# A change to a kernel

A Trainium2 kernel in raw Bass. Each change is traced through the code before it is run; then its result is given, and at the end why.

## The inputs

From the reference program:

~~~python
kernel_name = 'mk_adaln_ffn_d2_seqx_r4_6b55d6'
~~~

The reference program's inputs, by name, type and shape:

~~~text
x: float32 [16, 256, 512]
cond_2048: float32 [16, 512]
L0_cond_rms_weight: float32 [512]
L0_cond_Wk: float32 [512, 512]
L0_cond_Wo: float32 [512, 512]
L0_cond_ln_gamma: float32 [512]
L0_cond_ln_beta: float32 [512]
L0_ffn_w1: float32 [2048, 512]
L0_ffn_w2: float32 [2048, 512]
L0_ffn_w3: float32 [512, 2048]
L1_ffn_Wr: float32 [512, 8]
L1_ffn_We: float32 [8, 512, 512]
L1_ffn_be: float32 [8, 512]
~~~

## The kernel

This version passes the check below. Parts that the changes do not touch are left out, as marked.

~~~python
from contextlib import ExitStack
import concourse.bass as bass
from concourse import mybir
F32 = mybir.dt.float32
F32R = mybir.dt.float32r
BF16 = mybir.dt.bfloat16
I16 = mybir.dt.int16
I32 = mybir.dt.int32
U32 = mybir.dt.uint32
ALU = mybir.AluOpType
ACT = mybir.ActivationFunctionType
AX = mybir.AxisListType
P = 128
QD = 32
NQ = P // QD
# ... lines 16 to 18 left out
def adaln_ffn_moe(nc, x, cond, taps, rms_w, WkT, WoT, gamma, beta, w1T, w2T, w3T, Wr, We, be, out):
    B, S, D = x.shape
    FF = w1T.shape[1]
    E = We.shape[0]
    K = taps.shape[1]
    TOK = B * S
    NT = TOK // P
    TB = S // P
    BLK = 8
    NBLK = B * BLK
    KD = D // P
# ... lines 30 to 32 left out
    NI = D // NQ
    OB = 16
    CB = S // OB
    NCB = B * CB
    HB2 = NCB // 2
    NJ = D // 64
    BH = B // 2
    GI = 4
    NG = 64 // GI
    PADW = 3 * OB
    KEEP = 12
    RING = 8
    WCOUNT = float(D * FF)
    NK = 2 * NT
    MT = NK - 2 + E - 1
    UN = 4
# ... lines 49 to 55 stand in the diff
    CC = NK // 4
    assert K == OB and QD == 2 * OB and NCB == 2 * P and NT % RING == 0 and GI % 4 == 0
    assert S // BLK == QD and TB == 2 and KD == NQ and NBLK == P and K <= QD and D == CH
    assert NJ * OB == P and K * E == P and CB == OB and BH * CB == P
    ctx = ExitStack()
    with ctx:
        def sem(name):
            return ctx.enter_context(nc.semaphore(name))
        def dram(name, shape):
            return nc.dram_tensor(name, shape, F32, kind="Internal").ap()
        proj_d = dram("proj_scratch", (B, D))
        taps_d = dram("taps_scratch", (D, PADW))
        x1_d = out.rearrange("b s d -> (b s) d")
        z_d = nc.dram_tensor("z_scratch", (TOK + 1, ZW), I32, kind="Internal").ap()
# ... lines 70 to 72 left out
        def place(name, at, shape, dt=F32):
            n = 4 if dt in (F32, F32R) else 2
            size = n
            for s in shape[1:]:
                size *= s
            assert at >= 0 and at + size // 4 <= words, (name, at, size, words)
            return nc.alloc_sbuf_tensor_at(name, list(shape), dt, offset=base + 4 * at)
# ... lines 80 to 82 left out
        NI = D // NJ
        XW = place("XW", a_x, [P, 2, NI, CB + 1, BH])
        assert a_x + (NI + IL) * (CB + 1) * BH <= a_w12
# ... lines 86 to 88 left out
        a_bd = a_x + 2 * (CB + 1) * BH * NI
        BD = place("BD", a_bd, [P, NI, NJ, 2, OB])
        IA, IB, IC = (a_w3 - a_bd) // (2 * P), (a_T - a_bd) // (2 * P), (a_T + RING * D - a_bd) // (2 * P)
        assert (IA, IB, IC) == (28, 44, 60)
        a = a_bd + NI * 2 * P
        ST = [place(f"ST{i}", a - 4 * 2 * P + i * D, [P, CB // 2, NI]) for i in range(2)]
        GS = place("GS", a, [P, CB, BH, OB])
        V = place("V", a + BH * S, [P, KD, K, E])
        a_v = a + BH * S
# ... lines 98 to 108 left out
        assert OB * ZP <= (CB + 1) * BH * NI
        a_s = a_h + 4 * FF
        assert a + 2 * FF <= a_s
        Y = [place(f"Y{i}", a_s + D * i, [P, D]) for i in range(3)]
        QT = [QT0, place("QT1", a_s + D * 3, [P, KF, P], BF16)]
        PJ = [place(f"PJ{i}", a_s + D * (5 + i), [P, D]) for i in range(2)]
        X1 = [place(f"X1{i}", a_s + D * 8 + D // 2 * 5 + 2 * D + D * i, [P, D]) for i in range(2)]
        X1T = place("X1T", a_s + D * 7, [P, KD, P])
        JUNK = place("JUNK", a_s + D * 8, [P, D], BF16)
        WkS = place("WkS", a_s, [P, KD, D])
        WoS = place("WoS", a_s + KD * D, [P, KD, D])
        a = a_s + 8 * D
        Iy = [place(f"Iy{i}", a + D // 2 * (1 + i), [P, D], I16) for i in range(2)]
        Qy = [place(f"Qy{i}", a + D // 2 * (1 + i), [P, D], BF16) for i in range(2)]
        QyT = [place(f"QyT{i}", a + D // 2 * (3 + i), [P, KD, P], BF16) for i in range(2)]
# ... lines 124 to 130 stand in the diff
        a += 2 * D + FF // 2
        TZ = place("TZ", a, [P, KD, PADW])
        WRT = place("WRT", a + KD * PADW, [P, KD, E])
        SELK = place("SELK", a + KD * PADW + KD * E, [P, E])
        STEP = place("STEP", a + KD * PADW + KD * E + E, [1, E])
        LG0 = place("LG0", a + KD * PADW + KD * E + 2 * E, [P, P])
        assert KD * E + 2 * E + P <= KD * PADW
        a += KD * 2 * PADW
        IDF = place("IDF", a, [P, P])
        IDB = place("IDB", a + P, [P, P], BF16)
        sm = place("sm", a + P + P // 2, [P, 112])
        R = place("R", a_w3, [P, D])
        RT = place("RT", a_w3 + D, [P, KD, P])
        RW = place("RW", a_w3 + 2 * D, [P, D])
# ... lines 145 to 149 left out
        JUNKW = place("JUNKW", a_s + D * 3, [P, FF], BF16)
# ... lines 151 to 154 left out
        MSK = place("MSK", a_w3 + 7 * D + 3 * P, [P, B])
        AMX = place("AMX", a_w3 + 7 * D + 3 * P + B, [P, B])
        DOT, KSS, KRS, SCO, ATC = (sm[:, 64 + i:65 + i] for i in range(5))
        GMX, GSM = sm[0:1, 70:70 + B], EROW[:, 2 * P:2 * P + B]
# ... lines 159 to 173 left out
        NH = 2
        WPART = place("WPART", a_w3 + 7 * D + 3 * P + 2 * B + KD * B, [P, 12])
        NEXP = KD * D
# ... lines 177 to 184 left out
        BEB = place("BEB", 2 * (where[1] + 1) * NEXP, [P, E, D])
# ... lines 186 to 188 left out
        AOH = [place(f"AOH{i}", a_v - BH * S + CC * P // 2 * i, [P, P, CC], BF16) for i in range(2)]
# ... lines 190 to 220 left out
        assert a + MW + MT * UN + 16 <= a_s + 8 * D
        LG, L2, OH1, OH2, CAND, IOE = (place(n, a_s + 8 * D + NR * i, [P, NT, E]) for i, n in
                                       enumerate(("LG", "L2", "OH1", "OH2", "CAND", "IOE")))
        SA = LG
        GE = place("GE", a_s + 8 * D + 4 * NR, [1, MT, E])
        assert MT * E <= 2 * NR + 2 * NT
        a = a_s + 8 * D
# ... lines 228 to 234 left out
        assert a + 56 + UN * E <= a_s + 8 * D + 2 * NR
        a = a_s + 8 * D + 6 * NR
# ... lines 237 to 241 left out
        CUM = place("CUM", a_s + 8 * D + NR, [P, E, NT], BF16)
# ... lines 243 to 261 left out
        assert a <= a_s + 8 * D + 5 * (D // 2) + 2 * D + FF // 2
# ... lines 263 to 276 left out
        st_in, xw_copied, xw_v = [sem(f"st_in{i}") for i in range(2)], sem("xw_copied"), sem("xw_v")
        z_out, z_free = sem("z_out"), sem("z_free")
# ... lines 279 to 293 left out
        g_done, u_done, silu_done, hm_done = (sem(n) for n in ("g_done", "u_done", "silu_done", "hm_done"))
# ... lines 295 to 297 left out
        hint_done, qh_done, down_done, x1_done = (sem(n) for n in ("hint_done", "qh_done", "down_done", "x1_done"))
        bd_zero, bd_zero_v = sem("bd_zero"), sem("bd_zero_v")
        bd_in = [sem(f"bd_in{i}") for i in range(3)]
        conv_done, z_done = sem("conv_done"), sem("z_done")
        route_v, route_e = sem("route_v"), sem("route_e")
# ... lines 303 to 307 left out
        wh_done, w_low, be_in = sem("wh_done"), sem("w_low"), sem("be_in")
# ... lines 309 to 317 left out
        PIECES = [(0, 4), (4, 12), (12, IA), (IA, IB), (IB, IC), (IC, NI)]
        LATE_XW = 2 * (B - 2)
        def group(r):
            return r % NG
        def z_rows(h):
            return bass.AP(z_d.tensor, h * BH * S * ZW, [[OB * ZW, P], [ZW, OB], [1, ZW]])
        def piece_of(g):
            return next(i for i, (first, end) in enumerate(PIECES) if first <= GI * g < end)
# ... lines 326 to 349 left out
        def over(t, first, n):
            return t[:, first:first + n].rearrange("p (o n) -> p o n", o=1).broadcast_to([P, CC, n])
# ... lines 352 to 357 left out
        def _(sp):
# ... lines 359 to 366 left out
            sp.dma_start(RW[:], bass.AP(rms_w.tensor, 0, [[0, P], [1, D]])).then_inc(att_in, 16)
            sp.dma_start(QB[:], bass.AP(cond.tensor, D, [[0, P], [1, D]])).then_inc(att_in, 16)
# ... lines 369 to 371 left out
            sp.dma_start(GAM[:], bass.AP(gamma.tensor, 0, [[0, P], [1, D]])).then_inc(norm_in, 16)
            sp.dma_start(BET[:], bass.AP(beta.tensor, 0, [[0, P], [1, D]])).then_inc(norm_in, 16)
# ... lines 374 to 383 left out
            sp.dma_start(bass.AP(z_d.tensor, TOK * ZW, [[8, D // 8], [1, 8]]), TZ[0:D // 8, 0, 0:8].bitcast(I32)).then_inc(ext_in, 16)
            sp.dma_start(bass.AP(z_d.tensor, TOK * ZW + D, [[2, 1], [1, 2]]), TZ[0:1, 0, 0:2].bitcast(I32)).then_inc(ext_in, 16)
# ... lines 386 to 388 left out
            sp.dma_start(proj_d, PROJ[0:B, :]).then_inc(proj_out, 16)
# ... lines 390 to 392 left out
            def load_pj(b):
                if b >= 3:
                    sp.wait_ge(sum_done, TB * (b - 2))
                sp.dma_start(PJ[b % 2][:], bass.AP(proj_d.tensor, b * D, [[0, P], [1, D]])).then_inc(pj_in[b % 2], 16)
            def store_x1(n):
                sp.wait_ge(x1_done, n + 1)
                sp.dma_start(x1_d[n * P:n * P + P, :], X1[n % 2][:]).then_inc(x1_out[n % 2], 16)
            def load_xr(n):
                if n < KEEP + RING:
                    sp.wait_ge(w_tern, 12)
                else:
                    sp.wait_ge(x1_done, n - RING + 1)
                sp.dma_start(XR[:, n % RING, :], x.rearrange("b s d -> (b s) d")[n * P:n * P + P, :]).then_inc(x_in[n % RING], 16)
            def stage_xw(i):
                b, c = i // 2, i % 2
                for t in range(TB):
                    sp.wait_ge(x1_out[t], 16 * b + 16)
                if i >= 2:
                    sp.wait_ge(xw_copied, i - 1)
# ... lines 412 to 417 stand in the diff
                             bass.AP(x1_d.tensor, BH * S * D + IL, [[NI, P], [OB * D, (BH - 2) * CB], [1, NI - IL]])).then_inc(st_in[0], 16)
            def stage_last(b):
# ... lines 420 to 426 stand in the diff
                for j in range(NJ):
                    sp.dma_start(BD[j:P:NJ, first:end, j, :, :].rearrange("p i a o -> p i (a o)"),
                                 bass.AP(taps_d.tensor, (j * NI + first) * PADW, [[1, OB], [PADW, end - first], [1, 2 * OB]])) \
                        .then_inc(bd_in[i % 3], 16)
            def store_g(n):
                b, tt = n // TB, n % TB
                if n == 0:
                    sp.wait_ge(ext_in, 48)
                sp.wait_ge(g_read, n + 1)
                sp.dma_start(bass.AP(g_d.tensor, K - 1 + b * (S + OB) + tt * P,
                                        [[E * PITCH - 1, K], [PITCH, E], [1, P]]), GT[n % 2][:]).then_inc(g_out[n % 2], 16)
            def load_gs(b):
                for t in range(TB):
                    sp.wait_ge(g_out[t], 16 * b + 16)
                if b == BH:
                    sp.wait_ge(route_e, 1)
                sp.dma_start(GS[:, :, b % BH, :],
                             bass.AP(g_d.tensor, b * (S + OB), [[PITCH, P], [OB, CB], [1, OB]])).then_inc(gs_in, 16)
            def turn_y(n):
                sp.wait_ge(yqt_done, n + 1)
                if n >= 2:
                    sp.wait_ge(u_done, NH * (n - 1))
                sp.dma_start_transpose(QyT[n % 2][:], Qy[n % 2][:]).then_inc(qyt_in[n % 2], 16)
            def turn_h(n, h):
                k = KF // 2
                sp.wait_ge(qh_done, NH * n + h + 1)
                if n >= 2:
                    sp.wait_ge(down_done, n - 1)
                sp.dma_start_transpose(QT[n % 2][:, k * h:k * h + k, :], Qh[:, P * k * h:P * k * h + P * k]) \
                    .then_inc(qt_in[h][n % 2], 16)
            load_pj(1)
            load_pj(2)
            for c in range(1, 4):
                load_w3(c)
            sp.dma_start(bass.AP(g_d.tensor, 0, [[PITCH, P], [S + OB, B], [1, OB]]),
# ... lines 462 to 475 stand in the diff
                    store_x1(s - 3)
# ... lines 477 to 482 stand in the diff
                    load_xr(s + 5)
                if 4 <= s < NT:
                    stage_xw(s - 4)
                if tile(s - 4) and s - 4 < NT - 1:
                    store_g(s - 4)
# ... lines 488 to 498 stand in the diff
            sp.wait_ge(bd_zero_v, 3)
            sp.wait_ge(bd_in[0], 16 * NJ)
            load_bd(3)
            load_gs(B - 1)
            stage_last(B - 1)
            sp.wait_ge(bd_zero, 6)
            sp.wait_ge(bd_zero_v, 4)
            sp.wait_ge(bd_in[1], 16 * NJ)
            load_bd(4)
# ... lines 508 to 519 stand in the diff
            sp.wait_ge(conv_done, NG + 7)
            load_expert(0)
# ... lines 522 to 528 stand in the diff
            halves = [sp.value_load(FLAG[0:1, m:m + 1], min_val=16, max_val=32) for m in range(LATE)]
            for half in halves:
                sp.wait_ge(z_out, half)
                sp.sem_inc(z_free, 1)
            sp.wait_ge(conv_done, NG + 15)
            load_expert(3)
# ... lines 535 to 542 stand in the diff
            sp.wait_ge(acc_in, 16)
            def rows_of(m, i, _):
                if m == 1:
                    sp.wait_ge(first_done, 2)
                if 0 < m < UN:
                    sp.wait_ge(landed, sp.value_load(BEF4[0:1, m:m + 1], min_val=1, max_val=m + 1))
                if m >= UN:
                    counts = [sp.value_load(BEF[0:1, m, j:j + 1], min_val=16, max_val=scattered(0, MT)) for j in range(UN)]
                    for j, count in enumerate(counts):
                        sp.wait_ge(y_out[j], count)
                sp.sem_inc(rows_free, 1)
            over_slots(rows_of)
            for i in range(UN):
                sp.wait_ge(y_out[i], scattered(i, MT))
            sp.wait_ge(acc_done, 2 * E)
            sp.dma_start(bass.AP(out.tensor, ND * D, [[OB * D, CB], [S * D, BH], [1, D]]), ACC[:]).then_inc(out_done, 16)
            sp.wait_ge(out_done, 16)
        @block.gpsimd
        def _(pool):
# ... lines 562 to 572 left out
            pool.affine_select(out=MSK[:], in_=ONES[:, 0:B], compare_op=ALU.is_ge, fill=0.0, base=0,
                               pattern=[[-BLK, B]], channel_multiplier=1).then_inc(const, 1)
# ... lines 575 to 577 left out
            pool.affine_select(out=MSK[:], in_=MSK[:], compare_op=ALU.is_ge, fill=0.0, base=BLK - 1,
                               pattern=[[BLK, B]], channel_multiplier=-1)
# ... lines 580 to 620 left out
            def y_units(n):
                t = n % 2
                pool.wait_ge(w_step, 8)
                if n >= 2:
                    pool.wait_ge(silu_done, NH * (n - 1))
# ... lines 626 to 629 left out
            def h_scales(n):
                t = n % 2
                pool.wait_ge(hsq_done, NH * (n + 1))
# ... lines 633 to 636 left out
                pool.wait_ge(hmc_done, NH * (n + 1))
# ... lines 638 to 649 left out
            def taps_by_router():
                pool.wait_ge(w_tern, 12)
                pool.wait_ge(taps_in, 32)
                for k in range(KD):
                    i = pool.tensor_tensor(V[:, k], TZ[:, k, OB:2 * OB].rearrange("p (u o) -> p u o", o=1).broadcast_to([P, K, E]),
                                           WRT[:, k, :].rearrange("p (o e) -> p o e", o=1).broadcast_to([P, K, E]), ALU.mult)
                i.then_inc(v_done, 1)
            def stage(s):
                if s <= 0:
                    return
                if s == NT:
                    pool.wait_ge(u_done, NH * NT)
                if tile(s - 1):
                    h_scales(s - 1)
# ... lines 664 to 669 stand in the diff
                    pool.memset(BD[:, IC:NI], 0.0).then_inc(bd_zero, 1)
                if tile(s + 3):
                    rstd(s + 3)
                if tile(s + 2):
                    y_scales(s + 2)
                    y_units(s + 2)
                if tile(s + 4):
                    token_sum(s + 4)
                if s == 2:
                    taps_by_router()
                if s == 4:
                    pool.memset(XW[:, 0, :, 0, :], 0.0).then_inc(bd_zero, 1)
                if s == 18:
                    pool.wait_ge(x1_done, KEEP)
                    pool.memset(XW[:, 1, 0:IL, 0, :], 0.0).then_inc(bd_zero, 1)
# ... lines 685 to 698 left out
            pool.wait_ge(down_done, NT)
            pool.memset(BD[:, IA + 8:IB], 0.0).then_inc(bd_zero, 1)
            pool.wait_ge(x1_done, NT)
            pool.memset(BD[:, IB + 8:IC], 0.0).then_inc(bd_zero, 1)
            for t in range(TB):
                pool.wait_ge(x1_out[t], 16 * B)
            pool.wait_ge(x1t_done, NT)
            pool.iota(IOE[:].bitcast(I32), pattern=[[0, NT], [1, E]], base=0, channel_multiplier=0).then_inc(route_p, 1)
            pool.iota(IOS[:], pattern=[[1, P]], base=0, channel_multiplier=0).then_inc(route_p, 1)
            pool.iota(PIDI[:], pattern=[[0, 1]], base=0, channel_multiplier=1).then_inc(route_p, 1)
            pool.memset(ONB[:], 1.0).then_inc(route_p, 1)
            pool.memset(TRI[:], -1.0).then_inc(route_p, 1)
            pool.wait_ge(route_p, 5)
            pool.affine_select(out=TRI[:], in_=TRI[:], compare_op=ALU.is_ge, fill=0.0, base=0,
                               pattern=[[-1, P]], channel_multiplier=1).then_inc(route_p, 1)
            pool.memset(STEP[:], -1.0).then_inc(route_p, 1)
            pool.wait_ge(route_p, 7)
            pool.memset(STEP[:, 0:1], 4.0)
            pool.memset(STEP[:, 1:2], -3.0)
            pool.memset(STEP[:, 2:3], 1.0)
            pool.memset(STEP[:, 3:4], -3.0)
# ... lines 720 to 725 stand in the diff
                if m >= UZ:
                    pool.wait_ge(gate_done, m - UZ + 1)
                if m < LATE:
                    pool.wait_ge(z_free, m + 1)
                if m == LATE:
                    pool.wait_ge(z_out, 32)
                pool.indirect_dma_start(ZR[m % UZ][:, 0:ZW].bitcast(I32), None, z_d, bass.IndirectOffsetOnAxis(IDG[:, m:m + 1].bitcast(U32), 0)) \
                    .then_inc(zr_in[m % UZ], 16)
            def scatter(m):
                if m == 0:
                    pool.wait_ge(slots_done, 3)
                pool.wait_ge(ys_done, m + 1)
                pool.wait_ge(rows_free, m + 1)
                pool.indirect_dma_start(x1_d, bass.IndirectOffsetOnAxis(IDS[:, m:m + 1].bitcast(U32), 0), YS[m % UN][:], None,
# ... lines 740 to 747 left out
        def _(act):
# ... lines 749 to 769 left out
            nc.scalar.copy(PROJ[0:B, :], bank[4][0:B, :]).then_inc(proj_ev, 1)
# ... lines 771 to 783 left out
            def silu(n, c):
                p = NH * n + c
# ... lines 786 to 791 left out
            def cast_h(n, h):
                half = slice(FF // 2 * h, FF // 2 * h + FF // 2)
                act.wait_ge(hint_done, n + 1)
                nc.scalar.copy(Qh[:, half], Ih[:, half]).then_inc(qh_done, 1)
            def square_h(n, c):
                half = slice(FF // 2 * c, FF // 2 * c + FF // 2)
                act.wait_ge(hm_done, NH * n + c + 1)
# ... lines 799 to 802 left out
            def copy_x1t(n):
                act.wait_ge(x1t_done, n + 1)
                if n:
                    act.wait_ge(g_prod, n)
                nc.scalar.copy(X1T[:].rearrange("p k m -> p (k m)"), X1P).then_inc(x1t_read, 1)
            def copy_g(n):
                act.wait_ge(g_prod, n + 1)
                if n >= 2:
                    act.wait_ge(g_out[n % 2], 16 * (n // 2))
                nc.scalar.copy(GT[n % 2][:], GP7).then_inc(g_read, 1)
            def copy_xw(i):
                b, c = i // 2, i % 2
                rows = NI if b < BH else IL
                act.wait_ge(st_in[c], 16 * (i // 2 + 1))
                nc.scalar.copy(XW[:, b // BH, 0:rows, 1 + CB // 2 * c:1 + CB // 2 * (c + 1), b % BH],
# ... lines 818 to 821 left out
            def stage(s):
# ... lines 823 to 832 left out
                if tile(s - 3) and s <= NT:
                    copy_x1t(s - 3)
# ... lines 835 to 840 left out
                if tile(s - 3) and s <= NT:
                    copy_g(s - 3)
# ... lines 843 to 848 left out
                if 0 <= s - 5 < LATE_XW:
# ... lines 850 to 865 left out
            def evict(r):
                h, i = r // NG, GI * group(r)
                act.wait_ge(conv_done, r + 1)
                if r == 0:
                    act.wait_ge(down_done, NT - 1)
                    for half in range(2):
                        act.wait_ge(qt_in[half][(NT - 1) % 2], 16 * (NT // 2))
                nc.scalar.copy(ZS[h][:, :, 0:D].rearrange("p s (j i) -> p s j i", j=NJ)[:, :, :, i:i + GI],
                               bank[r % 4].rearrange("p (i j o) -> p o j i", i=GI, j=NJ)[:, ::-1]).then_inc(z_done, 1)
            def numbers(q):
                act.wait_ge(boh_done, 2 * q + 1)
                if q >= 2:
                    act.wait_ge(tab_done, q - 1)
                for c in range(listed(q)):
                    i = nc.scalar.activation(BOH[q % 2][:, c, 0, :], BOX[q % 2][:, c, :], ACT.Copy, scale=float(c + 1 + CC * (q // 2)))
                    if c % 4 == 3 or c == listed(q) - 1:
                        i.then_inc(num_done, 1)
# ... lines 883 to 894 stand in the diff
                    copy_g(NT - 1)
                    act.wait_ge(g_read, NT)
                    nc.scalar.dma_start(bass.AP(g_d.tensor, K - 1 + (B - 1) * (S + OB) + (TB - 1) * P,
                                                [[E * PITCH - 1, K], [PITCH, E], [1, P]]), GT[(NT - 1) % 2][:]).then_inc(g_out[(NT - 1) % 2], 16)
                if r == 8:
                    copy_lg(1)
                if r == 10:
                    act.wait_ge(route_v, 4)
                    nc.scalar.copy(ION[:], IOSB[:].rearrange("p (m o) -> p m o", o=1).broadcast_to([P, P, CC])).then_inc(route_e, 1)
                if r == 12:
                    act.wait_ge(route_v, VM2)
                    nc.scalar.activation(EX[:], M2[:], ACT.Exp).then_inc(route_e, 1)
                if r == 18:
                    act.wait_ge(zdt_done, 1)
# ... lines 909 to 911 left out
                if r in (27, 29):
                    high((r - 27) // 2)
            act.wait_ge(z_out, 16)
            act.wait_ge(gates_in, 2)
            act.wait_ge(z_done, 2 * NG)
            nc.scalar.dma_start(z_rows(1), ZS[1][:, :, 0:ZW].bitcast(I32)).then_inc(z_out, 16)
            def z_high(m, i):
                t = i % 2
                act.wait_ge(trz_done, m + 1)
                if m >= 2:
                    act.wait_ge(exp_done, m - 1)
                nc.scalar.copy(ZH[t][:].rearrange("p k m -> p (k m)"), bank[4 + t]).then_inc(zh_done, 1)
            z_high(0, 0)
            high(2)
            def slot(m, i, _):
                if m + 1 < MT and m + 1 != LATE:
# ... lines 928 to 935 stand in the diff
                if m + 1 == LATE:
                    z_high(m + 1, (i + 1) % UN)
            over_slots(slot)
        @block.vector
        def _(dve):
            def weight_abs(w, c):
                dve.wait_ge(w_in[w][c], 16)
                nc.vector.tensor_reduce(WPART[:, 4 * w + c:4 * w + c + 1], (stage0, stage1)[w][:, c, :], AX.X, ALU.add,
                                        apply_absolute_value=True).then_inc(w_absv, 1)
            def mean(w):
                dve.wait_ge(w_tot, w + 1)
                nc.vector.tensor_reduce(WSUM[w], bank[6][:, 4 * w:4 * w + 4], AX.X, ALU.add).then_inc(w_step, 1)
                dve.wait_ge(w_step, 4 * w + 1)
# ... lines 949 to 989 left out
            nc.vector.tensor_tensor(er, row, GMX.rearrange("o (b k) -> o b k", k=1).broadcast_to([1, B, BLK]),
# ... lines 991 to 996 left out
            nc.vector.tensor_tensor(ROWS[:].rearrange("o (b k) -> o b k", k=BLK), ee,
                                    GMX.rearrange("o (b k) -> o b k", k=1).broadcast_to([1, B, BLK]),
# ... lines 999 to 1042 left out
            def h_mul(n, c):
                p, half = NH * n + c, slice(FF // 2 * c, FF // 2 * c + FF // 2)
                dve.wait_ge(u_done, p + 1)
                dve.wait_ge(silu_done, p + 1)
                if n >= 2:
                    dve.wait_ge(hsq_done, NH * (n - 1))
                nc.vector.tensor_tensor(H[n % 2][:, half], SG[c][:], UP[c].rearrange("p a c -> p (a c)"), ALU.mult) \
                    .then_inc(hm_done, 1)
            def h_max(n, c):
                half = slice(FF // 2 * c, FF // 2 * c + FF // 2)
                dve.wait_ge(hm_done, NH * n + c + 1)
                nc.vector.tensor_reduce(HMC[n % 2][:, c:c + 1], H[n % 2][:, half], AX.X, ALU.max,
                                        apply_absolute_value=True).then_inc(hmc_done, 1)
            def h_quant(n):
# ... lines 1057 to 1060 left out
                nc.vector.tensor_scalar(Ih[:], H[n % 2][:], HQ[n % 2], QMAX, ALU.mult, ALU.min).then_inc(hint_done, 1)
            def x1_add(n):
                t = n % 2
                dve.wait_ge(down_done, n + 1)
# ... lines 1065 to 1070 left out
            def copy_last(b):
                dve.wait_ge(st_in[1], 16 * (LATE_XW // 2 + 1 + b - (B - 2)))
                nc.vector.tensor_copy(XW[:, 1, :, 1:1 + CB, b % BH], STB[:].rearrange("p k i -> p i k")).then_inc(xw_v, 1)
            WORK = {1: [(2, 2), (2, 3)]}
            def stage(s):
# ... lines 1076 to 1083 left out
                    y_max(s + 2)
                if tile(s - 1):
                    h_quant(s - 1)
                if tile(s):
                    h_mul(s, 0)
                    h_max(s, 0)
                for w, c in WORK.get(s, ()):
                    ternary(w, c)
                if tile(s + 3):
                    norm(s + 3)
                if tile(s):
                    h_mul(s, 1)
                    h_max(s, 1)
                if tile(s + 2):
# ... lines 1098 to 1107 stand in the diff
                    dve.wait_ge(const, 8)
                    nc.vector.tensor_reduce(SELK[:], IDF[:].rearrange("p (k e) -> p e k", e=E), AX.X, ALU.add).then_inc(const, 1)
            first_sum(0)
            stats(0)
            center(0)
            first_sum(1)
            stats(1)
            norm(0)
            y_max(0)
            center(1)
            norm(1)
            y_max(1)
            mean(1)
            y_quant(0)
# ... lines 1122 to 1142 left out
            nc.vector.memset(BD[:, IA:IA + 8], 0.0).then_inc(bd_zero_v, 1)
            nc.vector.memset(BD[:, IB:IB + 8], 0.0).then_inc(bd_zero_v, 1)
            for t in range(TB):
                dve.wait_ge(x1_out[t], 16 * B)
# ... lines 1147 to 1151 left out
            def low(e):
                dve.wait_ge(wh_done, e + 1)
                nc.vector.tensor_tensor(W2[:, where[e], 1], WRAW[e][:], W2[:, where[e], 0].bitcast(F32), ALU.subtract).then_inc(w_low, 1)
# ... lines 1155 to 1172 left out
            copy_last(B - 1)
# ... lines 1174 to 1208 left out
            v(nc.vector.scalar_tensor_tensor(out=upto[:], in0=STA.rearrange("p (o e) -> p o e", o=1).broadcast_to([P, NT, E]),
                                             scalar=float(P), in1=bank[4][:, 0:NR].rearrange("p (e n) -> p n e", n=NT),
                                             op0=ALU.mult, op1=ALU.add))
            for k, oh in enumerate((OH1, OH2)):
                v(nc.vector.tensor_tensor(CAND[:], oh[:], upto[:], ALU.mult))
                v(nc.vector.tensor_reduce(POS[:, NT * k:NT * k + NT], CAND[:], AX.X, ALU.add))
            v(nc.vector.tensor_scalar(MTI[:], POS[:], 1.0 / P, 0.5 / P - 0.5, ALU.mult, ALU.add))
            nc.vector.tensor_copy(MTB[:], MTI[:])
            v(nc.vector.scalar_tensor_tensor(out=SLB[:], in0=MTI[:], scalar=-float(P), in1=POS[:], op0=ALU.mult, op1=ALU.add))
            gates(1)
            dve.wait_ge(route_e, 3)
            dve.wait_ge(conv_done, NG + 3)
            for q in range(NK // CC):
                h = q % 2
# ... lines 1223 to 1228 stand in the diff
                nc.vector.tensor_tensor(AOH[h][:], ION[:], columns(SLB, q, P), ALU.is_equal).then_inc(oh_done, 1)
                if q == 1:
                    dve.wait_ge(zdh_done, 1)
                    nc.vector.tensor_tensor(ZDL[:].rearrange("p k m -> p (k m)"), bank[6],
                                            ZDH[:].rearrange("p k m -> p (k m)").bitcast(F32), ALU.subtract).then_inc(zdl_done, 1)
            v(nc.vector.tensor_tensor(GE[:], IOSF[0:1, 0:MT].rearrange("p (m o) -> p m o", o=1).broadcast_to([1, MT, E]),
                                      END[0:1, :].rearrange("p (o e) -> p o e", o=1).broadcast_to([1, MT, E]), ALU.is_ge))
            dve.wait_ge(route_p, 8)
            v(nc.vector.scalar_tensor_tensor(out=HEND[:], in0=STA[0:1, :], scalar=float(P),
                                             in1=bank[5][0:1, CH // 2:CH // 2 + NR].rearrange("p (e n) -> p e n", n=NT)[:, :, OB - 1],
                                             op0=ALU.mult, op1=ALU.add))
            v(nc.vector.memset(HSTEP[:], 0.0))
            v(nc.vector.tensor_tensor(HSTEP[:, 0:E - 1], HEND[:, 1:E], HEND[:, 0:E - 1], ALU.subtract))
            v(nc.vector.tensor_tensor(HSUM[:], GE[:, 0:UN, :], HSTEP[:].rearrange("p (o e) -> p o e", o=1).broadcast_to([1, UN, E]), ALU.mult))
# ... lines 1243 to 1263 left out
            v(nc.vector.tensor_scalar(IDS[:], PART, 1.0 / BH, 0.5 / BH - 0.5, ALU.mult, ALU.add))
            v(nc.vector.tensor_scalar(half, PART, 1.0 / P, 0.5 / P - 0.5, ALU.mult, ALU.add))
            v(nc.vector.tensor_scalar(TTOK[:], half, float(P - OB), None, ALU.mult))
            v(nc.vector.scalar_tensor_tensor(out=TTOK[:], in0=IDS[:], scalar=1.0 - OB * BH, in1=TTOK[:], op0=ALU.mult, op1=ALU.add))
# ... lines 1268 to 1270 left out
            low(0)
# ... lines 1272 to 1288 left out
            def acc_expert(e):
                n = e
                if n == 0:
                    dve.wait_ge(acc_in, 16)
                else:
                    dve.wait_ge(acc_done, n)
                dve.wait_ge(dense_done, n + 1)
                nc.vector.scalar_tensor_tensor(out=ACC[:], in0=bank[6 + n % 2], scalar=GD[:, e:e + 1], in1=ACC[:],
                                               op0=ALU.mult, op1=ALU.add).then_inc(acc_done, 1)
            def acc_bias(e):
                dve.wait_ge(acc_done, E + e)
                nc.vector.scalar_tensor_tensor(out=ACC[:], in0=BEB[:, e, :], scalar=GD[:, e:e + 1], in1=ACC[:],
                                               op0=ALU.mult, op1=ALU.add).then_inc(acc_done, 1)
            def z_low(m, i):
                t, zr = i % 2, ZR[m % UZ]
                dve.wait_ge(zh_done, m + 1)
                if m >= 2:
                    dve.wait_ge(exp_done, m - 1)
                nc.vector.tensor_tensor(ZL[t][:].rearrange("p k m -> p (k m)"), bank[4 + t],
                                        ZH[t][:].rearrange("p k m -> p (k m)").bitcast(F32), ALU.subtract).then_inc(zl_done, 1)
                nc.vector.tensor_scalar(SG2[i][:], KSL[:, m:m + 1], zr[:, D + 1:D + 2], zr[:, D:D + 1],
                                        ALU.mult, ALU.add).then_inc(gate_done, 1)
            z_low(0, 0)
            low(1)
# ... lines 1313 to 1325 stand in the diff
                    nc.vector.sem_inc(landed, 1)
                nc.vector.tensor_tensor(YS[i][:], bank[i], BEB[:, bass.ds(e, 1), :].rearrange("p o d -> p (o d)"),
                                        ALU.add).then_inc(bank_read, 1)
                if m == 0:
                    dve.wait_ge(turned, 1)
# ... lines 1331 to 1339 stand in the diff
                elif 0 <= m - 2 * E < E:
                    acc_bias(m - 2 * E)
            over_slots(slot, lambda m, n: registers(TEXP[0:1, m:n], mybir.EngineType.DVE, 0, E - 1))
        @block.tensor
        def _(pe):
            def weight_total(w):
                pe.wait_ge(w_abs, (2, 5, 9)[w])
                pe.wait_ge(w_absv, (2, 3, 3)[w])
                if w:
                    pe.wait_ge(w_step, 4 * w - 3)
                nc.tensor.matmul(bank[6][:, 4 * w:4 * w + 4], ONES[:], WPART[:, 4 * w:4 * w + 4],
                                 start=True, stop=True).then_inc(w_tot, 1)
            pe.wait_ge(const, 8)
            for c in range(NT // NQ):
# ... lines 1354 to 1385 left out
            nc.tensor.matmul(bank[4][0:B, :], AMX[:], RWO[:], start=True, stop=True).then_inc(proj_pe, 1)
            weight_total(1)
            def up(n, c):
                t, p = n % 2, NH * n + c
# ... lines 1390 to 1412 left out
                i.then_inc(u_done, 1)
            def down(n):
# ... lines 1415 to 1421 left out
                i.then_inc(down_done, 1)
# ... lines 1423 to 1439 left out
            def pick(h):
                pe.wait_ge(const, 9)
                pe.wait_ge(gs_in, 16 * BH * (h + 1))
                pe.wait_ge(g_read, NT if h else 20)
                for o in range(OB):
                    i = nc.tensor.matmul(LP[:, E * o:E * o + E], GS[:, :, :, o].rearrange("p k b -> p (k b)"), SELK[:],
                                         start=True, stop=True)
                i.then_inc(pre_done, 1)
            def conv(r):
                h, g = r // NG, group(r)
                if r == 0:
                    pe.wait_ge(xw_copied, 2 * BH)
                    pe.wait_ge(bd_zero, 1)
                    pe.wait_ge(silu_done, NH * NT)
                if r == 2:
# ... lines 1455 to 1462 stand in the diff
                    pe.wait_ge(z_done, r - 3)
                for i in range(GI):
                    for part in range(2):
                        rows = XW[:, h, GI * g + i, 1 - part:1 - part + CB, :].rearrange("p k b -> p (k b)")
                        x = nc.tensor.matmul(bank[r % 4][:, P * i:P * i + P], rows, BD[:, GI * g + i, :, 1 - part, :],
                                             start=(part == 0), stop=(part == 1))
                x.then_inc(conv_done, 1)
            def stage(s):
                if tile(s):
                    if s == 1:
                        weight_total(2)
                    up(s, 0)
                    if tile(s - 3):
# ... lines 1476 to 1532 left out
            def dense(n, first=0, last=KD):
                e = n
                pe.wait_ge(w_low, n + 1)
                if n == 0:
                    pe.wait_ge(zdl_done, 1)
                if n == 2:
                    pe.wait_ge(first_done, 2)
                if n >= 2:
                    pe.wait_ge(acc_done, n - 1)
                for k in range(first, last):
                    for j, (zz, part) in enumerate(((ZDH, 0), (ZDH, 1), (ZDL, 0))):
                        x = nc.tensor.matmul(bank[6 + n % 2], zz[:, k, :], W2[:, where[e], part, k, :],
                                             start=(k == 0 and j == 0), stop=(k == KD - 1 and j == 2))
                if last == KD:
                    x.then_inc(dense_done, 1)
# ... lines 1548 to 1555 left out
            dense(0)
            def slot(m, i, q):
                if m == 0:
                    pe.wait_ge(first_done, 1)
                if m + 1 < MT and m + 1 != LATE:
                    turn_r(m + 1, (i + 1) % UN)
                pe.wait_ge(zl_done, m + 1)
                if m < E:
                    pe.wait_ge(w_low, m + 1)
                if m < UN:
                    pe.wait_ge(z_done, 2 * NG - UN + 1 + m)
                for k in range(KD):
                    for n, (zz, part) in enumerate(((ZH, 0), (ZH, 1), (ZL, 0))):
                        x = nc.tensor.matmul(bank[i], zz[i % 2][:, k, :], W2[:, bass.ds(q, 1), part, k, :].rearrange("p o d -> p (o d)"),
                                             start=(k == 0 and n == 0), stop=(k == KD - 1 and n == 2))
                x.then_inc(exp_done, 1)
                if m == 0:
                    pe.wait_ge(acc_done, 1)
# ... lines 1574 to 1582 stand in the diff
            over_slots(slot, lambda m, n: registers(TPLC[0:1, m:n], mybir.EngineType.PE, 0, 10))
def kernel(**inputs):
    import numpy as np
    import concourse.bacc as bacc
    from concourse.bass_utils import run_bass_kernel_spmd
    arrays = {
        "x": inputs["x"],
        "cond": inputs["cond_2048"],
        "taps": np.asarray(inputs["cond_2048"]).T,
        "rms_w": inputs["L0_cond_rms_weight"],
        "WkT": np.asarray(inputs["L0_cond_Wk"]).T,
        "WoT": np.asarray(inputs["L0_cond_Wo"]).T,
        "gamma": inputs["L0_cond_ln_gamma"],
        "beta": inputs["L0_cond_ln_beta"],
# ... lines 1597 to 1601 left out
        "be": inputs["L1_ffn_be"],
# ... lines 1603 to 1613 left out
~~~

## The check

Each version is built for the chip and then run in the instruction-level simulator with its race detector on. The run must end, and the outputs must be finite and agree with the reference within bounds. A version can fail by a data race, a semaphore race, a deadlock, NaN or inf, wrong values, a read of memory that it has not written, or a refusal by the build. The simulator fills memory that was never written with NaN and refuses most reads of bytes that still belong to an earlier tile.

## Change 1, to the kernel above

~~~diff
--- before.py
+++ after.py
@@ -49,7 +49,7 @@
     UZ = 7
     ZW = D + 2
     ZP = D + 8
-    LATE = 3
+    LATE = 2
     IL = 56
     PITCH = B * (S + OB)
     ND = OB - 1
@@ -124,7 +124,7 @@
         a += D // 2 * 5
         GAM = place("GAM", a, [P, D])
         BET = place("BET", a + D, [P, D])
-        STL = place("STL", a - 4 * (D // 2), [P, BH - 2, CB, NI - IL])
+        STL = place("STL", a_s + 3 * D, [P, BH - 2, CB, NI - IL])
         STB = place("STB", a_s + 5 * D, [P, CB, NI])
         TMP = place("TMP", a + 2 * D, [P, FF], I16)
         TMPB = place("TMPB", a + 2 * D, [P, FF], BF16)
@@ -412,6 +412,7 @@
                 sp.dma_start(ST[c][:], bass.AP(x1_d.tensor, b * S * D + c * (CB // 2) * OB * D,
                                                [[NI, P], [OB * D, CB // 2], [1, NI]])).then_inc(st_in[c], 16)
             def stage_late():
+                sp.wait_ge(down_done, NT)
                 for t in range(TB):
                     sp.wait_ge(x1_out[t], 16 * (B - 2))
                 sp.dma_start(STL[:].rearrange("p b k i -> p (b k) i"),
@@ -420,7 +421,7 @@
                 for t in range(TB):
                     sp.wait_ge(x1_out[t], 16 * b + 16)
                 if b == B - 1:
-                    sp.wait_ge(xw_v, 2)
+                    sp.wait_ge(xw_v, 1)
                 sp.dma_start(STB[:], bass.AP(x1_d.tensor, b * S * D, [[NI, P], [OB * D, CB], [1, NI]])).then_inc(st_in[1], 16)
             def load_bd(i):
                 first, end = PIECES[i]
@@ -462,14 +463,10 @@
                          TZ[:, 0, 0:OB].rearrange("p (o u) -> p o u", o=1).broadcast_to([P, B, OB])).then_inc(ext_in, 16)
             def stage(s):
                 if s == NT:
-                    sp.wait_ge(u_done, NH * NT)
-                    stage_late()
                     sp.wait_ge(taps_out, 16)
                     sp.wait_ge(bd_zero_v, 1)
                     load_bd(0)
                     store_x1(s - 3)
-                    sp.wait_ge(bd_zero_v, 2)
-                    load_bd(1)
                 if tile(s + 1):
                     turn_y(s + 1)
                 if tile(s - 3) and s != NT:
@@ -477,6 +474,9 @@
                 if tile(s - 1):
                     turn_h(s - 1, 0)
                     turn_h(s - 1, 1)
+                if s == NT:
+                    sp.wait_ge(bd_zero_v, 2)
+                    load_bd(1)
                 if s % TB == 0 and TB < (s + 6) // TB < B:
                     load_pj((s + 6) // TB)
                 if KEEP <= s + 5 < NT:
@@ -488,11 +488,10 @@
                 if 6 <= s <= 32 and s % TB == 0 and s != 22:
                     for b in (BH, BH + 1) if s == 24 else ((s - 6) // TB,):
                         load_gs(b)
-                if s == NT:
+                if s == NT + 1:
+                    stage_last(B - 2)
                     sp.wait_ge(bd_zero, 3)
                     load_bd(2)
-                if s == NT + 1:
-                    stage_last(B - 2)
             pipeline(stage)
             load_gs(B - 2)
             sp.wait_ge(bd_zero, 5)
@@ -508,12 +507,16 @@
             sp.wait_ge(bd_zero, 4)
             sp.wait_ge(bd_in[2], 16 * NJ)
             load_bd(5)
+            stage_late()
             sp.wait_ge(x1t_done, NT)
             sp.dma_start(ACC[:], bass.AP(out.tensor, ND * D, [[OB * D, CB], [S * D, BH], [1, D]])).then_inc(acc_in, 16)
             def load_expert(e):
                 if e >= E // 2:
                     sp.wait_ge(wh_done, e - E // 2 + 1)
                 sp.dma_start(WRAW[e][:], We[e].rearrange("(k p) f -> p k f", p=P)).then_inc(w_in[1][e % (E // 2)], 16)
+            def load_bias(first, end):
+                sp.dma_start(BEB[:, first:end, :].rearrange("p e d -> p (e d)"),
+                             bass.AP(be.tensor, first * D, [[0, P], [1, (end - first) * D]])).then_inc(be_in, 16)
             sp.wait_ge(z_done, NG)
             sp.wait_ge(gates_in, 1)
             sp.dma_start(z_rows(0), ZS[0][:, :, 0:ZW].bitcast(I32)).then_inc(z_out, 16)
@@ -522,7 +525,7 @@
             sp.wait_ge(z_out, 16)
             sp.wait_ge(zdt_done, 1)
             load_expert(1)
-            sp.dma_start(BEB[:].rearrange("p e d -> p (e d)"), bass.AP(be.tensor, 0, [[0, P], [1, E * D]])).then_inc(be_in, 16)
+            load_bias(0, LATE)
             sp.wait_ge(conv_done, NG + 11)
             load_expert(2)
             sp.wait_ge(slots_done, 1)
@@ -535,8 +538,9 @@
             sp.wait_ge(conv_done, 2 * NG)
             sp.wait_ge(tab_done, NK // CC)
             sp.wait_ge(first_done, 1)
+            sp.wait_ge(z_out, 32)
+            load_bias(LATE, E)
             load_expert(4)
-            sp.wait_ge(z_out, 32)
             load_expert(5)
             load_expert(6)
             load_expert(7)
@@ -664,6 +668,7 @@
                 if tile(s - 1):
                     h_units(s - 1)
                 if s == NT:
+                    pool.wait_ge(hint_done, NT)
                     pool.memset(BD[:, 12:IA], 0.0).then_inc(bd_zero, 1)
                     pool.wait_ge(xw_copied, LATE_XW)
                     pool.memset(XW[:, 1, IL:NI, 0, :], 0.0)
@@ -720,6 +725,8 @@
             pool.memset(STEP[:, 4:5], -4.0)
             pool.memset(STEP[:, 5:6], 2.0)
             pool.memset(STEP[:, 7:8], 0.0).then_inc(route_p, 1)
+            pool.wait_ge(st_in[0], 16 * (LATE_XW // 2 + 1))
+            pool.tensor_copy(XW[:, 1, IL:NI, 1:1 + CB, 0:BH - 2], STL[:].rearrange("p b k i -> p i k b")).then_inc(bd_zero, 1)
             pool.wait_ge(ext_in, 48)
             pool.wait_ge(slots_done, 2)
             def gather(m):
@@ -883,12 +890,10 @@
             def high(e):
                 act.wait_ge(w_in[1][e % (E // 2)], 16 * (2 + 2 * e // E))
                 nc.scalar.copy(W2[:, where[e], 0], WRAW[e][:]).then_inc(wh_done, 1)
+            copy_x1t(NT - 2)
+            copy_g(NT - 2)
             for r in range(2 * NG):
                 evict(r)
-                if r == 0:
-                    copy_x1t(NT - 2)
-                if r == 1:
-                    copy_g(NT - 2)
                 if r == 2:
                     copy_x1t(NT - 1)
                 if r == 3:
@@ -928,8 +933,8 @@
                     z_high(m + 1, (i + 1) % UN)
                 if m == 0:
                     high(3)
-                if LATE <= m < LATE + E // 2:
-                    high(E // 2 + m - LATE)
+                if 3 <= m < 3 + E // 2:
+                    high(E // 2 + m - 3)
                 act.wait_ge(bank_read, m + 1)
                 act.wait_ge(gate_done, m + 1)
                 nc.scalar.activation(YS[i][:], YS[i][:], ACT.Copy, scale=SG2[i][:]).then_inc(ys_done, 1)
@@ -1098,10 +1103,8 @@
                     y_quant(s + 2)
                 if s == NT - 1:
                     nc.vector.memset(BD[:, 0:4], 0.0).then_inc(bd_zero_v, 1)
+                if s == NT:
                     nc.vector.memset(BD[:, 4:12], 0.0).then_inc(bd_zero_v, 1)
-                if s == NT:
-                    dve.wait_ge(st_in[0], 16 * (LATE_XW // 2 + 1))
-                    nc.vector.tensor_copy(XW[:, 1, IL:NI, 1:1 + CB, 0:BH - 2], STL[:].rearrange("p b k i -> p i k b")).then_inc(xw_v, 1)
                 if s == NT + 1:
                     copy_last(B - 2)
                 if s == 4:
@@ -1223,6 +1226,8 @@
                 if q >= 2:
                     dve.wait_ge(tab_done, q - 1)
                     dve.wait_ge(num_done, NUMS * (q - 1))
+                if q == 0:
+                    dve.wait_ge(bd_zero, 7)
                 nc.vector.tensor_tensor(BOX[h][:], over(IOSB, 0, MT), along(MTB, q, MT), ALU.is_equal).then_inc(boh_done, 1)
                 dve.wait_ge(boh_done, 2 * q + 1)
                 nc.vector.tensor_scalar(BOH[h][:, :, 1, :], BOX[h][:], PIDX[h], None, ALU.mult).then_inc(boh_done, 1)
@@ -1313,13 +1318,15 @@
             def slot(m, i, e):
                 if m + 1 < MT and m + 1 != LATE:
                     z_low(m + 1, (i + 1) % UN)
-                if LATE <= m < LATE + E // 2:
-                    low(E // 2 + m - LATE)
-                if m < E // 2:
+                if 3 <= m < 3 + E // 2:
+                    low(E // 2 + m - 3)
+                if m < LATE:
                     acc_expert(m)
+                if m == LATE:
+                    acc_expert(E // 2 - 1)
                 dve.wait_ge(exp_done, m + 1)
-                if m == 0:
-                    dve.wait_ge(be_in, 16)
+                if m in (0, LATE):
+                    dve.wait_ge(be_in, 16 if m == 0 else 32)
                 if m >= UN:
                     dve.wait_ge(y_out[i], 16 * (m // UN))
                 if UN <= m < 2 * UN - 1:
@@ -1331,9 +1338,10 @@
                     nc.vector.tensor_copy(BEF4[:], bank[6][0:1, UN * MT:UN * MT + UN])
                     nc.vector.tensor_copy(BEF[:].rearrange("o m j -> o j m"), bank[6][0:1, 0:UN * MT].rearrange("o (j m) -> o j m", j=UN)) \
                         .then_inc(first_done, 1)
-                if m < 2:
+                if m < LATE:
                     low(m + 2)
                 if m + 1 == LATE:
+                    acc_expert(LATE)
                     z_low(m + 1, (i + 1) % UN)
                 if 0 <= m - E - 1 < E // 2:
                     acc_expert(m - E - 1 + E // 2)
@@ -1455,8 +1463,8 @@
                     pe.wait_ge(hm_done, NH * NT)
                 if r == NG:
                     pe.wait_ge(xw_copied, LATE_XW)
-                    pe.wait_ge(xw_v, 3)
-                    pe.wait_ge(bd_zero, 4)
+                    pe.wait_ge(xw_v, 2)
+                    pe.wait_ge(bd_zero, 7)
                 if r < NG:
                     pe.wait_ge(bd_in[piece_of(g) % 3], 16 * NJ * (1 + piece_of(g) // 3))
                 if r >= 4:
@@ -1574,9 +1582,10 @@
                     for j in range(UN + 1):
                         x = nc.tensor.matmul(bank[6][0:1, MT * j:MT * j + MT], BEFF[:, j:j + 1], IDF[:, 0:MT], start=True, stop=True)
                     x.then_inc(turned, 1)
-                if m < E // 2 - 1:
+                if m < LATE:
                     dense(m + 1)
                 if m + 1 == LATE:
+                    dense(E // 2 - 1)
                     turn_r(m + 1, (i + 1) % UN)
                 if 0 <= m - E < E // 2:
                     dense(m - E + E // 2)
~~~

### Trace

1. The diff in order.
- `LATE` goes from 3 to 2.
- `STL` moves to `a_s + 3 * D`.
- `stage_late` gains a `down_done` wait and moves after `load_bd(5)`.
- `stage_last(B - 1)` waits `xw_v` 1.
- `load_bd(1)` and `load_bd(2)` move later, and the old `u_done` wait goes.
- The `BEB` load splits into `load_bias(0, LATE)` and `load_bias(LATE, E)`, both on `be_in`. The wait on `z_out` 32 moves up.
- Pool gains a `hint_done` wait, and takes over the `XW` copy from `STL` with `bd_zero` 7.
- Act does `copy_x1t(NT - 2)` and `copy_g(NT - 2)` before `evict(0)`. The `high` condition becomes the literal 3.
- DVE moves `memset(BD[:, 4:12])` to stage NT, drops its copy, waits `bd_zero` 7 at q = 0, and reorders `acc_expert` and the `be_in` waits.
- PE waits `xw_v` 2 and `bd_zero` 7, and does `dense(3)` in slot 1.

2. Sizes. `NBLK == P` gives B = 16, and `S // BLK == QD` gives S = 256, so NT = 32. D = 512, E = 8, NI = 64, CB = 16 and BH = 8. `STL` is 6*16*8 = 768 words, from a_s+1536 to a_s+2304. `QT1` starts at a_s+1536 and `STB` at a_s+2560. Does the late DMA overwrite live `QT1`? Its last reader is down(31), and `sp.wait_ge(down_done, NT)` comes first. That closes it. The later tenants of these words are partly in left-out lines. The printed guard is `dve.wait_ge(bd_zero, 7)` before the first `BOX` write.

3. `bd_zero` counts on Pool. Stage 4 gives 1, stage 18 gives 2, `BD[12:IA]` 3, `BD[IC:NI]` 4, then 5 and 6, and the new copy 7. PE waits 7 at r = NG = 16, before reading XW half 1. The copy writes rows 56..63, columns 0..5. `copy_last` writes columns 6 and 7, and Act writes rows 0..55. The pieces are disjoint, and all three producers are awaited. Pool reads SBUF only, which is legal.

4. `st_in[0]`. `stage_xw` makes 14 even loads and the late load is the 15th. The wait is 16*(14+1) = 240. Can load 15 help meet Act's wait for load 14? SP has passed `bd_zero` 5, and Pool reaches that only after `xw_copied` 28. Act's wait is therefore past. Closed.

5. `xw_v` now gets 1 from copy_last(14) and 2 from copy_last(15). SP waits 1 before refilling `STB`, and PE waits 2. `bd_zero_v`: stage 31 gives 1, stage 32 gives 2, then 3 and 4. SP waits 2 after `turn_h(31)`, and DVE reaches that memset without needing `load_bd(1)`. Pool's `hint_done` 32 wait follows `h_scales(31)`, which the quantisation needs, and `h_units(31)`.

6. Is there a cycle around r = NG? PE waits for Pool's copy, Pool for `stage_late`, and SP for `load_gs(15)`. That last needs Act's `g_out` after evict(3), hence only conv results below NG. Pool's `route_p` 5 and 7 are met by its own instructions. No cycle appears. The Act move needs PE to produce x1t(30) and g(30) before conv(4), which first waits `z_done`. The placing lines are left out, and no failure follows from what is printed.

7. Slots with LATE = 2.
- PE does dense(0), then slot 0 dense(1), then slot 1 dense(2), dense(3) and turn_r(2).
- dense(3) waits `acc_done` 2, which DVE gives at the head of slot 1, and `w_low` 4, from `low(3)` after `exp_done` 2. PE has issued that product already.
- DVE then does acc_expert(2) and z_low(2), and slot 2 does acc_expert(3). Banks 6 and 7 alternate under `acc_done`.
- High and low for experts 4..7 stay at slots 3..6.
- gather(2) waits `z_out` 32, which Act gives after the last evict.
- No deadlock appears.

8. Bias contents. Slot 0 uses expert 0 and slot 1 expert at most 1, the same bound that `if m < E: pe.wait_ge(w_low, m + 1)` relies on. The first load covers experts 0 and 1. Slot 2 waits 32 before any higher expert. The data ranges look right if the wait at 16 really identifies the first DMA.

9. Does it? Two DMAs now increment `be_in`: `load_bias(0, LATE)` after `zdt_done`, and `load_bias(LATE, E)` later. DVE waits `16 if m == 0 else 32`. The Trainium skill's DMA page says that with two DMAs in flight on one semaphore, engine completions of the later one can fill the count for the earlier. It also says that DMAs through one queue are not ordered in completion. So the second should be issued after the first is known complete, or after DVE has passed its wait, unless DVE already knows the first complete when it waits.

10. SP's waits between the two loads, one by one.
- `conv_done` NG+11 and NG+15 come from PE convolutions.
- `slots_done` 1 is for the routing flags.
- `z_out` concerns z stores.
- Then `conv_done` 2*NG, `tab_done`, `first_done` 1 and `z_out` 32.
- None waits `be_in`.

Could `first_done` 1 come from DVE slot 0, behind its `be_in` wait? PE slot 0 itself waits `first_done` 1 before its product, and DVE's `be_in` wait sits after `exp_done` 1. The increment in slot 0 is therefore the second, the one that `dense(2)` and `rows_of` await as 2. The value 1 exists before slot 0 and says nothing of the bias load.

11. Could `z_out` 32 carry the order? Act issues z_rows(1) after `z_out` 16, `gates_in` 2 and `z_done` 32, and none of these follows DVE's slot wait. DVE's q = 0..3 work behind `tab_done` is also before the slots. No printed instruction orders the second bias DMA after DVE's wait at 16, so both may be outstanding.

12. Neighbouring code treats the same shape explicitly: `sp.wait_ge(bd_in[0], 16 * NJ)` stands before `load_bd(3)` reuses that semaphore, and z_rows(1) stands behind `z_out` 16. The old `BEB` load was one DMA with one target, so it had no such question. Here the wait at 16 could be met by increments of the second DMA, while DVE reads `BEB[:, 0]`, unless DVE already knows the first load complete.

13. Weighing. The copy moved to Pool, the counts and the new dense order close on printed lines. The open fault is `be_in`: two DMAs on one semaphore and a wait at the intermediate value, with no order between that wait and the second issue. It holds in the dependency graph whatever the timing. In a typical run the first load lands long before and values come out right, so the race detector is the expected place of failure, as a semaphore race. The remaining doubt is a left-out line that waits `be_in`, and the hidden tenants of the new `STL` range.

Verdict before the run: it fails with a semaphore race (chance of passing: 24 in 100).

### Result

The version passed the check. It also gave the right result on a Trainium2 chip.

## Why change 1 passed

A near version failed with a data race:

~~~text
RaceCondition: Single-core race (core 0)
WRITE(STL_92) without proper synchronization with prior op WRITE(OH1_175) which is DVE instruction #463, but this WRITE is only synchronized with DVE instructions through #444. The current op is SDMA packets on HWDGE queue of SP (qSPDynamicHW) engines 0,1,2,3,4,5,6,7,8,9,10,11,12,13,14,15 (#345 on engine 0).
Prior Instruction I-8672 : DVE TensorTensor wait:S[route_v]>=17 out=[dt.float32@OH1_175_set:[[256, 128], [1, 256]]] in=[dt.float32@LG_173_set:[[256, 128], [1, 256]], dt.float32@M1_193_set:[[32, 128], [1, 32], [0, 8]]] op=AluOpType.is_equal  update:S[route_v]++1
[cut]
~~~

From that version to this one:

~~~diff
--- before.py
+++ after.py
@@ -125,5 +125,5 @@
         GAM = place("GAM", a, [P, D])
         BET = place("BET", a + D, [P, D])
-        STL = place("STL", a - 4 * (D // 2), [P, BH - 2, CB, NI - IL])
+        STL = place("STL", a_s + 3 * D, [P, BH - 2, CB, NI - IL])
         STB = place("STB", a_s + 5 * D, [P, CB, NI])
         TMP = place("TMP", a + 2 * D, [P, FF], I16)
@@ -413,4 +413,5 @@
                                                [[NI, P], [OB * D, CB // 2], [1, NI]])).then_inc(st_in[c], 16)
             def stage_late():
+                sp.wait_ge(down_done, NT)
                 for t in range(TB):
                     sp.wait_ge(x1_out[t], 16 * (B - 2))
@@ -1226,4 +1227,6 @@
                     dve.wait_ge(tab_done, q - 1)
                     dve.wait_ge(num_done, NUMS * (q - 1))
+                if q == 0:
+                    dve.wait_ge(bd_zero, 7)
                 nc.vector.tensor_tensor(BOX[h][:], over(IOSB, 0, MT), along(MTB, q, MT), ALU.is_equal).then_inc(boh_done, 1)
                 dve.wait_ge(boh_done, 2 * q + 1)
~~~

The easiest place to break was the late load into `STL`. In the near version `stage_late()` already ran after `load_bd(5)`, but `STL` kept its old address. That is a_s+4352 to a_s+5120, while `OH1`, at `a_s + 8 * D + NR * 2` with NR = 256, covers a_s+4608 to a_s+4864. The message names this pair: the SP DMA's write of `STL` is not ordered after DVE's `is_equal` write of `OH1`. In the kernel before change 1 the load came at `s == NT`, and DVE itself waited for it and copied `STL` out before its routing work.

The passing version moves `STL` to a_s+1536 to a_s+2304. `QT1` starts there, and `sp.wait_ge(down_done, NT)` holds the load until its last reader is done. On the other side, Pool waits `st_in[0]` at 240, copies `STL` and raises `bd_zero` to 7. `dve.wait_ge(bd_zero, 7)` stands before the first `BOX` write, likely to protect the range from its next tenant; removing only that wait was not run. The deciding rule comes from code and message: an overlay is safe only if it is ordered after its old and before its new neighbours in time, here by waits.

The trace in hindsight. Step 13 went wrong. It took the missing order found in steps 9 to 12, "None waits `be_in`", as enough for a checker failure; that order is missing, but those steps did not ask what DVE already knows at its wait. The full check accepted the two loads, so the missing explicit wait was not a fault to it. The evidence does not say why. Both bias loads, and `load_expert(2)` between them, are 128-partition DMAs on SP's queue, and DVE's `z_low(1)`, before the `be_in` wait, follows Act's wait for `load_expert(2)` in `high(2)`, so DVE likely knows the first load complete by then.

Step 11 weighed `z_out` 32 only for DVE's wait. The DMA page says a semaphore increment lands after every earlier write of its SDMA engine, across queues. Awaiting `z_rows(1)` therefore narrows the window, though no printed line proves the first bias load precedes it. The page's warning about a shared semaphore remains where the waiting engine does not already know the first DMA complete, and one correct chip run does not remove it.

Step 2 closed the new `STL` range with the right two waits. It never computed the old range against `OH1`, which would have shown why the address had to move. The counts in steps 3 to 5 and the slot order in step 7 hold.

To carry over. When a DMA into an overlaid buffer is moved later, compute its word range against every tenant live at the new time, and find one wait for the last old reader and one before the next writer. A missing wait between two same-queue DMAs that share a semaphore is a chip hazard by the skill page where a wait for less than the total is all that shows the first landed, but not by itself proof that this checker will fail.
